# A change to a kernel

A Trainium2 kernel in raw Bass. Each change is traced through the code before it is run; then its result is given, and at the end why.

## The inputs

From the reference program:

~~~python
kernel_name = 'mk_adj_preln_d1_adj_r2_d87f23'
_drawn_inputs = setup_inputs
def setup_inputs(seed: int=0):
    np.random.seed(seed)
    _w = jnp.asarray
    def _rec_inputs():
        import jax
        import jax.numpy as jnp
        _gk = jax.random.key(seed)
        x = -0.0002928 + 1 * jax.random.normal(jax.random.fold_in(_gk, 1), (4096, 512), jnp.float32)
        _a = jax.random.bernoulli(jax.random.fold_in(_gk, 2), 0.000976562, (4096, 4096))
        _a = jnp.logical_or(_a, jnp.swapaxes(_a, -1, -2))
        _a = jnp.logical_or(_a, jnp.eye(4096, dtype=bool))
        _af = _a.astype(jnp.float32)
        adj = _af
        return (x, adj)
    x, adj = _rec_inputs()
    def _L0_gnn_setup():
        import jax, jax.numpy as jnp
        import numpy as np
        import math
        SENT_DIM = 512
        N_SENT = 2048
        key = jax.random.key(seed)
        ks = jax.random.split(key, 8)
        D = SENT_DIM
        s = 1.0 / math.sqrt(D)
        return {'sent_embed': jax.random.normal(ks[0], (N_SENT, D), dtype=jnp.float32), 'adj_tensor': jax.random.randint(ks[1], (N_SENT, N_SENT), 0, 2).astype(jnp.float32), 'W_q': jax.random.uniform(ks[2], (D, D), jnp.float32, -s, s), 'b_q': jax.random.uniform(ks[3], (D,), jnp.float32, -s, s), 'W_k': jax.random.uniform(ks[4], (D, D), jnp.float32, -s, s), 'b_k': jax.random.uniform(ks[5], (D,), jnp.float32, -s, s), 'W_v': jax.random.uniform(ks[6], (D, D), jnp.float32, -s, s), 'b_v': jax.random.uniform(ks[7], (D,), jnp.float32, -s, s)}
    _L0_gnn_all = _L0_gnn_setup()
    _L0_gnn_in = {k: v for k, v in _L0_gnn_all.items() if k in ('W_q', 'b_q', 'W_k', 'b_k', 'W_v', 'b_v')}
    del _L0_gnn_all
    return {'x': x, 'adj': adj, 'L0_gnn_W_q': _L0_gnn_in['W_q'], 'L0_gnn_b_q': _L0_gnn_in['b_q'], 'L0_gnn_W_k': _L0_gnn_in['W_k'], 'L0_gnn_b_k': _L0_gnn_in['b_k'], 'L0_gnn_W_v': _L0_gnn_in['W_v'], 'L0_gnn_b_v': _L0_gnn_in['b_v']}
def setup_inputs(seed=0):
    import zlib
    import numpy as np
    out = dict(_drawn_inputs(seed))
    spreads = {}
    factors = {'L0_gnn_W_q': 5.579,
     'L0_gnn_b_q': 8.0,
     'L0_gnn_W_k': 5.623,
     'L0_gnn_b_k': 8.0,
     'L0_gnn_b_v': 3.31}
    for name, (base, spread) in spreads.items():
        noise = np.random.default_rng([zlib.crc32(name.encode()), seed]).standard_normal(out[name].shape)
        drawn = base * np.exp(spread * noise) if base else spread * noise
        out[name] = jnp.asarray(drawn.astype(out[name].dtype))
    for name, factor in factors.items():
        out[name] = (out[name] * factor).astype(out[name].dtype)
    return out
~~~

## The kernel

This version passes the check below. Parts that the changes do not touch are left out, as marked.

~~~python
from contextlib import ExitStack
import concourse.bass as bass
from concourse import mybir
# ... lines 4 to 9 stand in the diff
ABSMAX = bass.bass_isa.ReduceOp.absmax
P = 128
NODES = 4096
DIM = 512
KC = DIM // P
TILES = NODES // P
# ... lines 16 to 21 stand in the diff
EPS = 1e-5
SCALE = 1.0 / DIM ** 0.5
MASKED = -10000.0
LOWEST = -3.0e38
TINY = 1e-30
EXPONENT = 0x7F800000
HEADROOM = 16.0
P_SCALE = 16384.0
def adj_preln_attention(nc, x, adj, wq, bq, wk, bk, wv, bv, out):
    ctx = ExitStack()
    with ctx:
        def sb(name, shape, dt):
            return ctx.enter_context(nc.sbuf_tensor(name, shape, dt))
        def pb(name, shape, dt=F32):
            return ctx.enter_context(nc.psum_tensor(name, shape, dt))
        def sem(name):
            return ctx.enter_context(nc.semaphore(name))
        hT_hi = sb("hT_hi", [P, KC, NODES], F16)
        hT_lo = sb("hT_lo", [P, KC, NODES], F16)
        rows = sb("rows", [P, TILES, DIM], F32)
        v_pair = rows[:, :, :].bitcast(F16)
# ... lines 43 to 58 stand in the diff
        run_max = [sb(f"run_max{u}", [P, CHUNKS], F32) for u in range(2)]
        neg_max = [sb(f"neg_max{u}", [P, 1], F32) for u in range(2)]
        sums = [sb(f"sums{u}", [P, CHUNKS], F32) for u in range(2)]
        bv_all = sb("bv_all", [P, DIM], F32)
        row_sum = sb("row_sum", [P, 1], F32)
        row_inv = sb("row_inv", [P, 1], F32)
        row_out = [sb(f"row_out{u}", [P, 1], F32) for u in range(2)]
        mag_v = sb("mag_v", [P, KC], F32)
        mag_m = sb("mag_m", [P, KC + 1], F32)
        mag = [mag_v, mag_m]
        mag_all = [sb("mag_all_v", [P, KC], F32), sb("mag_all_m", [P, KC + 1], F32)]
        top = [sb(f"top{k}", [P, 1], F32) for k in range(2)]
        up = [sb(f"up{k}", [P, 1], F32) for k in range(2)]
        up_inv = [sb(f"up_inv{k}", [P, 1], F32) for k in range(2)]
        gain = sb("gain", [P, 1], F32)
        neg_gain = sb("neg_gain", [P, 1], F32)
        gain_inv = sb("gain_inv", [P, 1], F32)
        masked_at = sb("masked_at", [P, 1], F32)
        out_gain = sb("out_gain", [P, 1], F32)
        bq_bk = sb("bq_bk", [P, 1], F32)
        b_cols = sb("b_cols", [P, 2, KC], F32)
        zeros = sb("zeros", [P, P], F32)
        stats = sb("stats", [P, GROUP, 6], F32)
        mean_var = sb("mean_var", [P, GROUP, 2], F32)
        mean = sb("mean", [P, TILES], F32)
        var_eps = sb("var_eps", [P, TILES], F32)
        root = sb("root", [P, TILES], F32)
        rstd = sb("rstd", [P, TILES], F32)
        newton = sb("newton", [P, GROUP], F32)
        half = KC * DIM
        wv_sb = ring[0][:, 0:half].rearrange("p (k n) -> p k n", k=KC)
        wk_sb = ring[0][:, half:2 * half].rearrange("p (k n) -> p k n", k=KC)
        wq_sb = ring[1][:, 0:half].rearrange("p (k n) -> p k n", k=KC)
        wvT = ring[1][:, half:2 * half].bitcast(F16).rearrange("p (s k n) -> p s k n", s=2, k=KC)
        wvT_hi, wvT_lo = wvT[:, 0], wvT[:, 1]
# ... lines 94 to 113 stand in the diff
            wvT_scaled_hi wvT_scaled_lo m_scaled_hi m_scaled_lo u_scaled
            stats_ready aggregated var_ready root_ready inv_root newton_seq rstd_ready
            normed hT_ready hT_hi_ready hT_lo_ready dots_done
# ... lines 117 to 128 stand in the diff
            def back(self, k=1):
                d = self.u - k
                return At(self.half + d // 2, d % 2)
        def known(v):
            return isinstance(v, int)
        def tile_in(g, j):
            return At(g * (GROUP // 2) + j // 2, j % 2)
        def after(eng, name, value):
            s = S[name] if isinstance(name, str) else name
            if not known(value) or value > 0:
                eng.wait_ge(s, value)
        def wide(ap3, n):
            if known(n):
                return ap3[:, :, n * P:(n + 1) * P]
            return ap3[:, :, bass.ds(n * P, P)]
        def cols(ap3, k, n):
            if known(n):
                return ap3[:, k, n * P:(n + 1) * P]
            return ap3[:, k, bass.ds(n * P, P)]
        def tile_of(ap3, n, a, b):
# ... lines 149 to 154 stand in the diff
            sp.dma_start(wv_sb, wv.rearrange("(k p) n -> p k n", p=P)).then_inc(S["wv_loaded"], 16)
            sp.dma_start(bv_all[:, :], bv.rearrange("(o n) -> o n", o=1).partition_broadcast(P)
                         .rearrange("p o n -> p (o n)")).then_inc(S["bv_loaded"], 16)
            for j, b in enumerate((bq, bk)):
                sp.dma_start(b_cols[:, j, :], b.rearrange("(k p) -> p k", p=P),
                             allow_slow_non_contiguous=True).then_inc(S["bias_loaded"], 16)
            sp.dma_start(wq_sb, wq.rearrange("(k p) n -> p k n", p=P)).then_inc(S["wqk_loaded"], 16)
            sp.dma_start(wk_sb, wk.rearrange("(k p) n -> p k n", p=P)).then_inc(S["wqk_loaded"], 16)
            x_groups = x.rearrange("(g t p) d -> g p t d", t=GROUP, p=P)
            sp.dma_start(rows[:, 0:GROUP, :], x_groups[0]).then_inc(S["x_loaded"], 16)
            with sp.Fori(1, GROUPS - 1) as g:
                first = sp.snap(g * GROUP)
                sp.wait_ge(S["x_loaded"], 16 * g)
                sp.dma_start(rows[:, bass.ds(first, GROUP), :],
                             x_groups[bass.ds(g, 1)].rearrange("o p t d -> (o p) t d")
                             ).then_inc(S["x_loaded"], 16)
            sp.wait_ge(S["x_loaded"], 16 * (GROUPS - 1))
            after(sp, "m_scaled_lo", KC)
            sp.dma_start(rows[:, TILES - GROUP:TILES, :], x_groups[GROUPS - 1]).then_inc(S["x_loaded"], 16)
            def start(n):
                return n * P if known(n) else sp.snap(n * P)
            def load_adj(at, row, q):
                w = NODES // QUARTERS
                sp.dma_start(ring[at.u][:, q * w:(q + 1) * w],
                             adj[bass.ds(row, P), q * w:(q + 1) * w]).then_inc(adj_loaded[at.u][q], 16)
            for q in range(QUARTERS):
                load_adj(At(0, 0), 0, q)
            def step(at, has_next=True, stores=True, prev=True, reload=True):
                row, row_back, row_next = start(at.n - 2), start(at.n - 1), start(at.n + 1)
                for q in range(QUARTERS):
                    if has_next:
                        if prev:
                            after(sp, "p_ready", CHUNKS * at.back().n + 2 * q + 2)
                        load_adj(at.back(-1), row_next, q)
# ... lines 189 to 201 stand in the diff
            step(At(1, 1))
            with sp.Fori(2, TILES // 2 - 1) as i:
                step(At(i, 0))
                step(At(i, 1))
            last = TILES // 2 - 1
            step(At(last, 0))
# ... lines 208 to 215 stand in the diff
            nc.gpsimd.memset(zeros[:, :], 0.0).then_inc(S["zeros_ready"], 1)
            pool.wait_ge(S["ident_zero"], 1)
            nc.gpsimd.affine_select(out=ident[:, :], in_=ident[:, :], compare_op=ALU.not_equal, fill=1.0,
                                    base=0, pattern=[[-1, P]], channel_multiplier=1
                                    ).then_inc(S["ident_ready"], 1)
            for k in range(2):
                after(pool, "mag_ready", k + 1)
                nc.gpsimd.partition_all_reduce(mag_all[k][:, :], mag[k][:, :], P, ABSMAX
                                               ).then_inc(S["mag_reduced"], 1)
            def low_v(at):
                after(pool, "v_copied", at.n + 1)
                nc.gpsimd.tensor_tensor(tile_of(v_pair, at.n, DIM, 2 * DIM), v_f32[at.u][:, :],
                                        tile_of(v_pair, at.n, 0, DIM), ALU.subtract
                                        ).then_inc(S["v_lo_ready"], 1)
            with pool.Fori(0, TILES // 2) as i:
# ... lines 231 to 233 left out
        def _(pe):
            pe.wait_ge(S["ident_ready"], 1)
            pe.wait_ge(S["wv_loaded"], 16)
            for k in range(KC):
                for e in range(KC):
                    mm = pe.transpose(wvT_bank[k][:, e, :], wv_sb[:, e, k * P:(k + 1) * P], ident[:, :])
# ... lines 240 to 262 stand in the diff
                                      ident[:, :])
                mm.then_inc(S["hT_ready"], 1)
            def project_v(at):
                after(pe, "hT_lo_ready", at.n + 1)
                after(pe, "v_copied", at.n - 1)
                for k in range(KC):
                    for j, (a, b) in enumerate(((hT_hi, wvT_hi), (hT_hi, wvT_lo), (hT_lo, wvT_hi))):
                        mm = pe.matmul(v_bank[at.u][:, :], cols(a, k, at.n), b[:, k, :],
                                       start=(k == 0 and j == 0), stop=(k == KC - 1 and j == 2))
                mm.then_inc(S["v_ready"], 1)
            def fold_t(at):
                after(pe, "t_copied", at.n)
                for k in range(KC):
                    for j, (a, b) in enumerate(((hT_hi, m_hi), (hT_hi, m_lo), (hT_lo, m_hi))):
                        mm = pe.matmul(t_bank[:, :], cols(a, k, at.n), b[:, k, :],
                                       start=(k == 0 and j == 0), stop=(k == KC - 1 and j == 2))
                mm.then_inc(S["t_ready"], 1)
            def transpose_t(at):
                after(pe, "t_copied", at.n + 1)
                after(pe, "tT_lo_ready", at.n)
                for k in range(KC):
                    mm = pe.transpose(tT_bank[:, k, :], t_rows[:, k * P:(k + 1) * P], ident[:, :])
                mm.then_inc(S["tT_ready"], 1)
            def scores(at, c):
                if c == 0:
                    after(pe, "tT_lo_ready", at.n + 1)
                after(pe, "scored", CHUNKS * at.n + c - 1)
                span = slice(c * CHUNK, (c + 1) * CHUNK)
                for k in range(KC):
                    for j, (a, b) in enumerate(((tT_hi, hT_hi), (tT_hi, hT_lo), (tT_lo, hT_hi))):
# ... lines 293 to 312 stand in the diff
            def step(at, own=True, prev=True, older=True, fold=True):
# ... lines 314 to 321 stand in the diff
                        weigh_v(at.back(), c - 1)
                    if c == 2 and fold:
                        fold_t(at.back(-1))
                    if c == 3 and fold:
                        transpose_t(at.back(-1))
# ... lines 327 to 339 stand in the diff
                group(g)
# ... lines 341 to 347 stand in the diff
                step(At(i, 0))
                step(At(i, 1))
            last = TILES // 2 - 1
            step(At(last, 0))
            step(At(last, 1), fold=False)
            step(At(last + 1, 0), own=False, fold=False)
            weigh_v(At(last, 1), CHUNKS - 1)
        @block.scalar
        def _(act):
# ... lines 357 to 359 left out
            for k in range(KC):
                after(act, "wvT_ready", k + 1)
                nc.scalar.activation(wvT_hi[:, k, :], flat(wvT_bank[k]), ACT.Copy, scale=up[0][:, 0:1]
                                     ).then_inc(S["wvT_scaled_hi"], 1)
            def square_root(g):
                after(act, "var_ready", g + 1)
                span = slice(g * GROUP, (g + 1) * GROUP) if known(g) else bass.ds(g * GROUP, GROUP)
# ... lines 367 to 375 stand in the diff
                                     ).then_inc(S["hT_hi_ready"], 1)
            def copy_v(at):
                after(act, "v_ready", at.n + 1)
                nc.scalar.copy(tile_of(v_pair, at.n, 0, DIM), v_bank[at.u][:, :])
                after(act, "v_lo_ready", at.n - 1)
                nc.scalar.copy(v_f32[at.u][:, :], v_bank[at.u][:, :]).then_inc(S["v_copied"], 1)
            def high_m(k):
# ... lines 383 to 396 stand in the diff
                        high_t(At(0, 0))
            def high_t(at):
                after(act, "tT_ready", at.n + 1)
                nc.scalar.copy(tT_hi[at.u][:, :, :], tT_bank[:, :, :]).then_inc(S["tT_hi_ready"], 1)
# ... lines 401 to 422 stand in the diff
            group(GROUPS - 1, roots=False, own_t=True)
            copy_v(tile_in(GROUPS - 1, GROUP - 1))
            step(At(0, 0), prev=False)
            step(At(0, 1))
            with act.Fori(1, TILES // 2 - 1) as i:
                step(At(i, 0))
                step(At(i, 1))
            last = TILES // 2 - 1
            step(At(last, 0))
            step(At(last, 1), fold=False)
            step(At(last + 1, 0), fold=False)
        @block.vector
        def _(dve):
            v = nc.vector
            seq = [0]
            def link(ins):
                seq[0] += 1
                ins.then_inc(S["scale_seq"], 1)
                dve.wait_ge(S["scale_seq"], seq[0])
            def flat(ap3):
                return ap3.rearrange("p k n -> p (k n)")
            def magnitude(k):
                after(dve, "mag_reduced", k + 1)
                link(v.tensor_reduce(top[k][:, :], mag_all[k][:, :], AX_X, ALU.max))
                link(v.tensor_scalar(top[k][:, :], top[k][:, :], TINY, None, ALU.max))
                link(v.tensor_scalar(up_inv[k][:, :].bitcast(I32), top[k][:, :].bitcast(I32), EXPONENT, None,
                                     ALU.bitwise_and))
                link(v.tensor_scalar(up_inv[k][:, :], up_inv[k][:, :], 1.0 / HEADROOM, None, ALU.mult))
                v.reciprocal(up[k][:, :], up_inv[k][:, :]).then_inc(S["scales_ready"], 1)
                after(dve, "scales_ready", k + 1)
            def row_stats(n, j):
                v.bn_stats(stats[:, j, :], tile_of(rows, n, 0, DIM)).then_inc(S["stats_ready"], 1)
            def aggregate(j):
                v.bn_aggr(mean_var[:, j, :], stats[:, j, :]).then_inc(S["aggregated"], 1)
            def group_span(g):
                return slice(g * GROUP, (g + 1) * GROUP) if known(g) else bass.ds(g * GROUP, GROUP)
            def group_var(g):
                after(dve, "aggregated", GROUP * g + GROUP)
                v.tensor_copy(mean[:, group_span(g)], mean_var[:, :, 0])
                v.tensor_scalar(var_eps[:, group_span(g)], mean_var[:, :, 1], EPS, None, ALU.add
                                ).then_inc(S["var_ready"], 1)
            def group_rstd(g):
                r, span = rstd[:, group_span(g)], group_span(g)
                after(dve, "root_ready", g + 1)
                v.reciprocal(r, root[:, span]).then_inc(S["inv_root"], 1)
                after(dve, "inv_root", g + 1)
                v.tensor_tensor(newton[:, :], r, r, ALU.mult).then_inc(S["newton_seq"], 1)
                after(dve, "newton_seq", 2 * g + 1)
                v.scalar_tensor_tensor(out=newton[:, :], in0=newton[:, :], scalar=-0.5, in1=var_eps[:, span],
                                       op0=ALU.mult, op1=ALU.mult).then_inc(S["newton_seq"], 1)
                after(dve, "newton_seq", 2 * g + 2)
                v.scalar_tensor_tensor(out=r, in0=newton[:, :], scalar=1.5, in1=r,
                                       op0=ALU.add, op1=ALU.mult).then_inc(S["rstd_ready"], 1)
            def normalise(at):
                n = slice(at.n, at.n + 1) if known(at.n) else bass.ds(at.n, 1)
                after(dve, "hT_ready", at.n - 1)
                after(dve, "dots_done", at.n - 1)
                v.tensor_scalar(normal[at.u][:, :], tile_of(rows, at.n, 0, DIM), mean[:, n], rstd[:, n],
                                ALU.subtract, ALU.mult).then_inc(S["normed"], 1)
            def largest(dst, src):
                return v.tensor_reduce(dst, src, AX_X, ALU.max, apply_absolute_value=True)
            dve.wait_ge(S["zeros_ready"], 1)
            dve.wait_ge(S["bias_loaded"], 32)
            for j, w in enumerate((b_wide, bk_wide)):
                for k in range(KC):
                    v.tensor_scalar(w[:, k, :], zeros[:, :], b_cols[:, j, k:k + 1], None, ALU.add
                                    ).then_inc(S["wide_ready"], 1)
            dve.wait_ge(S["wv_loaded"], 16)
            for k in range(KC):
                last = largest(mag_v[:, k:k + 1], wv_sb[:, k, :])
            last.then_inc(S["mag_ready"], 1)
            magnitude(0)
            v.tensor_scalar(out_gain[:, :], up_inv[0][:, :], 1.0 / P_SCALE, None, ALU.mult)
            for k in range(KC):
                after(dve, "wvT_scaled_hi", k + 1)
                v.scalar_tensor_tensor(out=wvT_lo[:, k, :], in0=flat(wvT_bank[k]), scalar=up[0][:, 0:1],
                                       in1=wvT_hi[:, k, :], op0=ALU.mult, op1=ALU.subtract
                                       ).then_inc(S["wvT_scaled_lo"], 1)
            for g in range(2):
                after(dve, "x_loaded", 16 * g + 16)
                for j in range(GROUP):
                    row_stats(GROUP * g + j, j)
                    after(dve, "stats_ready", GROUP * g + j + 1)
                    aggregate(j)
                group_var(g)
# ... lines 508 to 533 stand in the diff
                at_n = slice(at.n, at.n + 1) if known(at.n) else bass.ds(at.n, 1)
                v.scalar_tensor_tensor(out=dot_waste[:, :], in0=normal[at.u][:, :], scalar=0.0,
                                       in1=w_all[:, :], op0=ALU.max, op1=ALU.mult,
                                       accum_out=s_all[:, at_n]).then_inc(S["dots_done"], 1)
            def low_h(at):
                after(dve, "hT_hi_ready", at.n + 1)
# ... lines 540 to 545 stand in the diff
                                       in1=m_hi[:, k, :], op0=ALU.mult, op1=ALU.subtract
                                       ).then_inc(S["m_scaled_lo"], 1)
            def group(g, stats_too=True, roots=True, own_m=False, own_t=False, more=True):
                for j in range(GROUP):
                    at = tile_in(g, j)
                    if stats_too:
# ... lines 552 to 559 stand in the diff
                            after(dve, "stats_ready", at.n + 2 * GROUP + 1)
                        normalise(at.back(-1))
                    if stats_too:
                        aggregate(j)
# ... lines 564 to 570 stand in the diff
                    if own_t and j == 2:
                        low_t(At(0, 0))
                if stats_too:
                    group_var(g + 2)
            def copy_t(at):
                after(dve, "t_ready", at.n + 1)
                after(dve, "tT_ready", at.n)
                v.tensor_tensor(t_rows[:, :], t_bank[:, :], u_all[:, :], ALU.add).then_inc(S["t_copied"], 1)
            def copy_s(at):
                col = s_all[:, at.n:at.n + 1] if known(at.n) else s_all[:, bass.ds(at.n, 1)]
                v.tensor_copy(s_tile[at.u][:, :], col).then_inc(S["s_tile_ready"], 1)
            def low_t(at):
                after(dve, "tT_hi_ready", at.n + 1)
                v.tensor_tensor(tT_lo[at.u][:, :, :], tT_bank[:, :, :], tT_hi[at.u][:, :, :], ALU.subtract
                                ).then_inc(S["tT_lo_ready"], 1)
            def mask(at, c):
                g = CHUNKS * at.n + c
                part = ring[at.u][:, c * CHUNK:(c + 1) * CHUNK]
# ... lines 589 to 591 left out
                if c % 2 == 0:
                    after(dve, adj_loaded[at.u][c // 2], 16 * at.half + 16)
                v.scalar_tensor_tensor(out=part, in0=z_bank[c % 2][:, :], scalar=s_tile[at.u][:, 0:1], in1=part,
                                       op0=ALU.add, op1=ALU.mult).then_inc(S["scored"], 1)
                after(dve, "scored", g + 1)
                v.tensor_scalar(penalty[c % 2][:, :], part, 0.0, masked_at[:, 0:1], ALU.is_equal, ALU.mult
# ... lines 598 to 603 left out
                v.tensor_tensor_reduce(out=part, in0=part, in1=penalty[c % 2][:, :], scale=1.0, scalar=start,
                                       op0=ALU.add, op1=ALU.max, accum_out=run_max[at.u][:, c:c + 1]
                                       ).then_inc(S["masked"], 1)
            def finish_max(at):
                after(dve, "masked", CHUNKS * at.n + CHUNKS)
# ... lines 609 to 618 stand in the diff
                after(dve, "sum_ready", at.n + 1)
                v.reciprocal(row_inv[:, :], row_sum[:, :]).then_inc(S["inv_ready"], 1)
                after(dve, "inv_ready", at.n + 1)
# ... lines 622 to 649 stand in the diff
                        low_t(at.back(-1))
# ... lines 651 to 657 stand in the diff
            group(GROUPS - 2, stats_too=False)
            group(GROUPS - 1, stats_too=False, roots=False, own_t=True, more=False)
            after(dve, "dots_done", TILES)
            v.tensor_scalar(s_all[:, :], s_all[:, :], bq_bk[:, 0:1], up[1][:, 0:1], ALU.add, ALU.mult
                            ).then_inc(S["s_all_ready"], 1)
            dve.wait_ge(S["s_all_ready"], 1)
            copy_s(At(0, 0))
            dve.wait_ge(S["bv_loaded"], 16)
            after(dve, "v_lo_ready", TILES)
            step(At(0, 0), prev=False, older=False)
# ... lines 668 to 670 left out
            with dve.Fori(2, TILES // 2 - 1) as i:
                step(At(i, 0))
                step(At(i, 1))
            last = TILES // 2 - 1
            step(At(last, 0))
            step(At(last, 1), fold=False)
            step(At(last + 1, 0), own=False, fold=False)
            finish(At(last, 1))
_INS = ["x", "adj", "L0_gnn_W_q", "L0_gnn_b_q", "L0_gnn_W_k", "L0_gnn_b_k", "L0_gnn_W_v", "L0_gnn_b_v"]
def kernel(**inputs):
# ... lines 681 to 690 left out
    out = nc.dram_tensor("out", (NODES, DIM), F32, kind="ExternalOutput").ap()
# ... lines 692 to 694 left out
~~~

## The check

Each version is built for the chip and then run in the instruction-level simulator with its race detector on. The run must end, and the outputs must be finite and agree with the reference within bounds. A version can fail by a data race, a semaphore race, a deadlock, NaN or inf, wrong values, a read of memory that it has not written, or a refusal by the build. The simulator fills memory that was never written with NaN and refuses most reads of bytes that still belong to an earlier tile.

## Change 1, to the kernel above

~~~diff
--- before.py
+++ after.py
@@ -4,6 +4,7 @@
 F32 = mybir.dt.float32
 F16 = mybir.dt.float16
 I32 = mybir.dt.int32
+U32 = mybir.dt.uint32
 ALU = mybir.AluOpType
 ACT = mybir.ActivationFunctionType
 AX_X = mybir.AxisListType.X
@@ -16,6 +17,8 @@
 CHUNK = 512
 CHUNKS = NODES // CHUNK
 BLOCKS = CHUNK // P
+SQ = 32
+QUADS = P // SQ
 QUARTERS = 4
 GROUP = 4
 GROUPS = TILES // GROUP
@@ -43,16 +46,16 @@
         ring = [sb(f"ring{u}", [P, NODES], F32) for u in range(2)]
         m_hi = sb("m_hi", [P, KC, DIM], F16)
         m_lo = sb("m_lo", [P, KC, DIM], F16)
-        probs = [sb(f"probs{u}", [P, CHUNK], F32) for u in range(2)]
-        pT_hi = [sb(f"pT_hi{u}", [P, BLOCKS, P], F16) for u in range(2)]
-        pT_lo = [sb(f"pT_lo{u}", [P, BLOCKS, P], F16) for u in range(2)]
+        p_pair = [sb(f"p_pair{u}", [P, CHUNK, 2], F16) for u in range(2)]
+        p_turned = [sb(f"p_turned{u}", [P, CHUNK, 2], F16) for u in range(2)]
+        pT_pair = [sb(f"pT_pair{u}", [P, BLOCKS, P, 2], F16) for u in range(2)]
         penalty = [sb(f"penalty{u}", [P, CHUNK], F32) for u in range(2)]
         tT_hi = [sb(f"tT_hi{u}", [P, KC, P], F16) for u in range(2)]
         tT_lo = [sb(f"tT_lo{u}", [P, KC, P], F16) for u in range(2)]
         t_rows = sb("t_rows", [P, DIM], F32)
         u_all = sb("u_all", [P, DIM], F32)
-        x_again = [sb(f"x_again{u}", [P, DIM], F32) for u in range(2)]
-        o_rows = [sb(f"o_rows{u}", [P, DIM], F32) for u in range(2)]
+        x_again = sb("x_again", [P, DIM], F32)
+        o_rows = sb("o_rows", [P, DIM], F32)
         ident = sb("ident", [P, P], F32)
         s_all = sb("s_all", [P, TILES], F32)
         s_tile = [sb(f"s_tile{u}", [P, 1], F32) for u in range(2)]
@@ -94,20 +97,22 @@
         m_f32 = rows[:, TILES - GROUP:TILES, :]
         w_all = penalty[0]
         dot_waste = penalty[1]
-        b_wide, bk_wide = (x_again[u][:, :].rearrange("p (k n) -> p k n", k=KC) for u in range(2))
-        normal = x_again
-        v_f32 = o_rows
+        def as_rows(pair):
+            return pair[:, :, :].rearrange("p c s -> p (c s)").bitcast(F32)
+        b_wide, bk_wide = (as_rows(b).rearrange("p (k n) -> p k n", k=KC) for b in p_turned)
+        normal = [as_rows(b) for b in p_turned]
+        v_f32 = [as_rows(b) for b in p_pair]
         z_bank = [pb(f"z{u}", [P, CHUNK]) for u in range(2)]
-        pT_bank = [pb(f"pT{u}", [P, BLOCKS, P]) for u in range(2)]
+        p_bank = [pb(f"p{u}", [P, CHUNK]) for u in range(2)]
         o_bank = [pb(f"o{u}", [P, DIM]) for u in range(2)]
         t_bank = pb("t", [P, DIM])
         tT_bank = pb("tT", [P, KC, P])
-        wvT_bank = [pT_bank[0][:, :, :], pT_bank[1][:, :, :],
-                    t_bank[:, :].rearrange("p (k n) -> p k n", k=KC), tT_bank[:, :, :]]
-        m_bank = [b.rearrange("p k n -> p (k n)") for b in wvT_bank]
-        hT_bank = pT_bank
+        hT_bank = [b[:, :].rearrange("p (k n) -> p k n", k=KC) for b in p_bank]
+        wvT_bank = hT_bank + [t_bank[:, :].rearrange("p (k n) -> p k n", k=KC), tT_bank[:, :, :]]
+        u_bank, w_bank, bq_bk_bank = o_bank[0][:, :], o_bank[1][:, :], z_bank[0][:, 0:1]
+        m_bank = [z_bank[1][:, :], t_bank[:, :], tT_bank[:, :, :].rearrange("p k n -> p (k n)"), o_bank[0][:, :]]
         v_bank = z_bank
-        names = """wv_loaded wqk_loaded bias_loaded bv_loaded x_loaded x_back_a x_back_b
+        names = """wv_loaded wqk_loaded bias_loaded bv_loaded x_loaded x_back stored
             ident_zero ident_ready zeros_ready
             wvT_ready wide_ready m_ready bias_products_ready
             m_copied u_copied w_copied bqbk_copied mag_ready mag_reduced scale_seq scales_ready
@@ -117,12 +122,10 @@
             v_ready v_copied v_lo_ready s_all_ready
             t_ready t_copied tT_ready tT_hi_ready tT_lo_ready s_tile_ready
             z_ready scored penalised masked max_ready
-            p_ready pT_ready pT_hi_ready pT_lo_ready o_ready pv_done
+            p_ready p_hi_ready p_lo_ready turned moved_by_vector moved_by_scalar pv_done
             sum_ready inv_ready row_out_ready o_scaled finished""".split()
         S = {n: sem(n) for n in names}
         adj_loaded = [[sem(f"adj_loaded{u}{q}") for q in range(QUARTERS)] for u in range(2)]
-        x_back = [S["x_back_a"], S["x_back_b"]]
-        stored = [sem("stored_a"), sem("stored_b")]
         class At:
             def __init__(self, half, u):
                 self.half, self.u, self.n = half, u, half * 2 + u
@@ -149,6 +152,15 @@
             if known(n):
                 return ap3[:, n, a:b]
             return ap3[:, bass.ds(n, 1), a:b].rearrange("p o d -> p (o d)")
+        def quadrant_moves(copy, u, targets):
+            for p in targets:
+                for q in range(QUADS):
+                    src = p_turned[u][q * SQ:(q + 1) * SQ, :, :].rearrange(
+                        "c (m b a) s -> c m b (a s)", m=BLOCKS, b=QUADS)[:, :, p, :]
+                    dst = pT_pair[u][p * SQ:(p + 1) * SQ, :, q * SQ:(q + 1) * SQ, :].rearrange(
+                        "c m a s -> c m (a s)")
+                    ins = copy(dst, src)
+            return ins
         block = ctx.enter_context(nc.Block())
         @block.sync
         def _(sp):
@@ -189,13 +201,12 @@
                     if q == 1 and stores:
                         done = at.back(2)
                         after(sp, "finished", done.n + 1)
-                        sp.dma_start(out[bass.ds(row, P), :], o_rows[done.u][:, :]).then_inc(stored[done.u], 16)
+                        sp.dma_start(out[bass.ds(row, P), :], o_rows[:, :]).then_inc(S["stored"], 16)
                     if q == 2 and reload:
                         m = at.back()
-                        after(sp, "finished", m.n - 1)
-                        sp.dma_start(x_again[m.u][:, :], x[bass.ds(row_back, P), :]).then_inc(x_back[m.u], 16)
+                        after(sp, "finished", m.n)
+                        sp.dma_start(x_again[:, :], x[bass.ds(row_back, P), :]).then_inc(S["x_back"], 16)
             after(sp, "v_ready", TILES)
-            after(sp, "dots_done", TILES)
             step(At(0, 0), prev=False, stores=False, reload=False)
             step(At(0, 1), stores=False)
             step(At(1, 0))
@@ -208,8 +219,7 @@
             step(At(last, 1), has_next=False)
             step(At(last + 1, 0), has_next=False)
             step(At(last + 1, 1), has_next=False, reload=False)
-            for u in range(2):
-                sp.wait_ge(stored[u], 16 * (TILES // 2))
+            after(sp, "stored", 16 * TILES)
         @block.gpsimd
         def _(pool):
             nc.gpsimd.memset(ident[:, :], 0.0).then_inc(S["ident_zero"], 1)
@@ -240,23 +250,24 @@
                 mm.then_inc(S["wvT_ready"], 1)
             pe.wait_ge(S["wqk_loaded"], 32)
             pe.wait_ge(S["wide_ready"], 2 * KC)
-            for dst, lhs, rhs in ((o_bank[0], b_wide, wk_sb), (o_bank[1], bk_wide, wq_sb)):
+            for dst, lhs, rhs in ((u_bank, b_wide, wk_sb), (w_bank, bk_wide, wq_sb)):
                 for e in range(KC):
-                    pe.matmul(dst[:, :], lhs[:, e, :], rhs[:, e, :], start=(e == 0), stop=(e == KC - 1))
+                    pe.matmul(dst, lhs[:, e, :], rhs[:, e, :], start=(e == 0), stop=(e == KC - 1))
             for e in range(KC):
-                mm = pe.matmul(z_bank[0][:, 0:1], bk_wide[:, e, :], b_cols[:, 0, e:e + 1],
+                mm = pe.matmul(bq_bk_bank, bk_wide[:, e, :], b_cols[:, 0, e:e + 1],
                                start=(e == 0), stop=(e == KC - 1))
             mm.then_inc(S["bias_products_ready"], 1)
-            for d in range(KC):
-                after(pe, "wvT_scaled_lo", d + 1)
+            def product_m(d):
+                if d == 1:
+                    after(pe, "wvT_scaled_lo", KC)
+                if d == KC - 1:
+                    after(pe, "u_copied", 1)
                 for e in range(KC):
                     mm = pe.matmul(m_bank[d], wq_sb[:, e, d * P:(d + 1) * P], wk_sb[:, e, :],
                                    start=(e == 0), stop=(e == KC - 1))
                 mm.then_inc(S["m_ready"], 1)
             def transpose_h(at):
                 after(pe, "normed", at.n + 1)
-                if known(at.n):
-                    after(pe, "m_copied", min(at.n + 1, 2))
                 after(pe, "hT_lo_ready", at.n - 1)
                 for k in range(KC):
                     mm = pe.transpose(hT_bank[at.u][:, k, :], normal[at.u][:, k * P:(k + 1) * P],
@@ -293,20 +304,18 @@
                         mm = pe.matmul(z_bank[c % 2][:, :], a[at.u][:, k, :], b[:, k, span],
                                        start=(k == 0 and j == 0), stop=(k == KC - 1 and j == 2))
                 mm.then_inc(S["z_ready"], 1)
-            def transpose_p(at, c):
-                after(pe, "p_ready", CHUNKS * at.n + c + 1)
-                after(pe, "pT_lo_ready", CHUNKS * at.n + c - 1)
-                for b in range(BLOCKS):
-                    mm = pe.transpose(pT_bank[c % 2][:, b, :], probs[c % 2][:, b * P:(b + 1) * P], ident[:, :])
-                mm.then_inc(S["pT_ready"], 1)
             def weigh_v(at, c):
+                if c == 0 and known(at.n) and at.n == 0:
+                    after(pe, "v_lo_ready", TILES)
                 if c == 0:
                     after(pe, "o_scaled", at.n - 1)
-                after(pe, "pT_lo_ready", CHUNKS * at.n + c + 1)
+                after(pe, "moved_by_vector", CHUNKS * at.n + c + 1)
+                after(pe, "moved_by_scalar", CHUNKS * at.n + c + 1)
                 for b in range(BLOCKS):
                     j = c * BLOCKS + b
-                    for s, (a, off) in enumerate(((pT_hi, 0), (pT_hi, DIM), (pT_lo, 0))):
-                        mm = pe.matmul(o_bank[at.u][:, :], a[c % 2][:, b, :], v_pair[:, j, off:off + DIM],
+                    for s, (part, off) in enumerate(((0, 0), (0, DIM), (1, 0))):
+                        mm = pe.matmul(o_bank[at.u][:, :], pT_pair[c % 2][:, b, :, part],
+                                       v_pair[:, j, off:off + DIM],
                                        start=(c == 0 and b == 0 and s == 0),
                                        stop=(c == CHUNKS - 1 and b == BLOCKS - 1 and s == 2))
                 mm.then_inc(S["pv_done"], 1)
@@ -314,8 +323,6 @@
                 for c in range(CHUNKS):
                     if own:
                         scores(at, c)
-                    if prev:
-                        transpose_p(at.back(), c)
                     if c == 0 and older:
                         weigh_v(at.back(2), CHUNKS - 1)
                     if c > 0 and prev:
@@ -327,13 +334,20 @@
             def group(g, fold=False):
                 for j in range(GROUP):
                     at = tile_in(g, j)
-                    transpose_h(at)
+                    if not (known(at.n) and at.n <= 1):
+                        transpose_h(at)
                     if not (known(at.n) and at.n == 0):
                         project_v(at.back())
                     if fold and j == 0:
                         fold_t(At(0, 0))
                     if fold and j == 1:
                         transpose_t(At(0, 0))
+            product_m(0)
+            product_m(1)
+            transpose_h(At(0, 0))
+            product_m(2)
+            transpose_h(At(0, 1))
+            product_m(3)
             after(pe, "bqbk_copied", 1)
             group(0)
             with pe.Fori(1, GROUPS - 1) as g:
@@ -341,7 +355,7 @@
             after(pe, "m_scaled_lo", KC)
             group(GROUPS - 1, fold=True)
             project_v(tile_in(GROUPS - 1, GROUP - 1))
-            after(pe, "v_lo_ready", TILES)
+            after(pe, "v_copied", TILES)
             step(At(0, 0), prev=False, older=False)
             step(At(0, 1), older=False)
             with pe.Fori(1, TILES // 2 - 1) as i:
@@ -367,9 +381,6 @@
                 nc.scalar.activation(root[:, span], var_eps[:, span], ACT.Sqrt).then_inc(S["root_ready"], 1)
             square_root(0)
             square_root(1)
-            for d in range(KC):
-                after(act, "m_ready", d + 1)
-                nc.scalar.copy(m_f32[:, d, :], m_bank[d]).then_inc(S["m_copied"], 1)
             def high_h(at):
                 after(act, "hT_ready", at.n + 1)
                 nc.scalar.activation(wide(hT_hi, at.n), hT_bank[at.u][:, :, :], ACT.Relu
@@ -383,14 +394,18 @@
                 after(act, "scales_ready", 2)
                 nc.scalar.activation(m_hi[:, k, :], m_f32[:, k, :], ACT.Copy, scale=up[1][:, 0:1]
                                      ).then_inc(S["m_scaled_hi"], 1)
+            def copy_m(d):
+                after(act, "m_ready", d + 1)
+                nc.scalar.copy(m_f32[:, d, :], m_bank[d]).then_inc(S["m_copied"], 1)
             def group(g, roots=True, own_m=False, own_t=False):
                 for j in range(GROUP):
                     at = tile_in(g, j)
-                    high_h(at)
+                    if not (known(at.n) and at.n <= 1):
+                        high_h(at)
+                    if own_m:
+                        high_m(j)
                     if not (known(at.n) and at.n == 0):
                         copy_v(at.back())
-                    if own_m:
-                        high_m(j)
                     if j == 0 and roots:
                         square_root(g + 1)
                     if own_t and j == 2:
@@ -401,22 +416,36 @@
             def exp(at, c):
                 if c == 0:
                     after(act, "max_ready", at.n + 1)
-                after(act, "pT_ready", CHUNKS * at.n + c - 1)
-                nc.scalar.activation(probs[c % 2][:, :], ring[at.u][:, c * CHUNK:(c + 1) * CHUNK], ACT.Exp,
+                after(act, "p_lo_ready", CHUNKS * at.n + c - 1)
+                nc.scalar.activation(p_bank[c % 2][:, :], ring[at.u][:, c * CHUNK:(c + 1) * CHUNK], ACT.Exp,
                                      bias=neg_max[at.u][:, 0:1], scale=gain[:, 0:1],
                                      accum_out=sums[at.u][:, c:c + 1]).then_inc(S["p_ready"], 1)
             def high_p(at, c):
-                after(act, "pT_ready", CHUNKS * at.n + c + 1)
+                after(act, "p_ready", CHUNKS * at.n + c + 1)
+                after(act, "turned", CHUNKS * at.n + c - 1)
+                nc.scalar.mul(p_pair[c % 2][:, :, 0], p_bank[c % 2][:, :], P_SCALE
+                              ).then_inc(S["p_hi_ready"], 1)
+            def move_p(at, c):
+                after(act, "turned", CHUNKS * at.n + c + 1)
                 after(act, "pv_done", CHUNKS * at.n + c - 1)
-                nc.scalar.mul(pT_hi[c % 2][:, :, :], pT_bank[c % 2][:, :, :], P_SCALE
-                              ).then_inc(S["pT_hi_ready"], 1)
+                quadrant_moves(nc.scalar.copy, c % 2, (0, 1)).then_inc(S["moved_by_scalar"], 1)
             def step(at, prev=True, fold=True):
                 for c in range(CHUNKS):
                     if c == 4 and fold:
                         high_t(at.back(-1))
                     if prev:
                         exp(at.back(), c)
+                        if c:
+                            move_p(at.back(), c - 1)
                         high_p(at.back(), c)
+                if prev:
+                    move_p(at.back(), CHUNKS - 1)
+            copy_m(0)
+            copy_m(1)
+            high_h(At(0, 0))
+            copy_m(2)
+            high_h(At(0, 1))
+            copy_m(3)
             group(0, roots=False, own_m=True)
             with act.Fori(1, GROUPS - 1) as g:
                 group(g)
@@ -508,26 +537,12 @@
             group_rstd(0)
             group_rstd(1)
             dve.wait_ge(S["bias_products_ready"], 1)
-            after(dve, "rstd_ready", 1)
+            after(dve, "rstd_ready", 2)
             normalise(At(0, 0))
-            v.tensor_copy(w_all[:, :], o_bank[1][:, :]).then_inc(S["w_copied"], 1)
-            v.tensor_copy(bq_bk[:, :], z_bank[0][:, 0:1]).then_inc(S["bqbk_copied"], 1)
-            v.tensor_copy(u_all[:, :], o_bank[0][:, :]).then_inc(S["u_copied"], 1)
-            dve.wait_ge(S["u_copied"], 1)
-            largest(mag_m[:, KC:KC + 1], u_all[:, :])
-            for k in range(KC):
-                after(dve, "m_copied", k + 1)
-                last = largest(mag_m[:, k:k + 1], m_f32[:, k, :])
-            link(last)
-            v.tensor_scalar(mag_m[:, KC:KC + 1], mag_m[:, KC:KC + 1], 1.0 / DIM, None, ALU.mult
-                            ).then_inc(S["mag_ready"], 1)
-            magnitude(1)
-            link(v.tensor_scalar(gain[:, :], up_inv[1][:, :], SCALE, None, ALU.mult))
-            v.tensor_scalar(neg_gain[:, :], gain[:, :], -1.0, None, ALU.mult)
-            link(v.reciprocal(gain_inv[:, :], gain[:, :]))
-            v.tensor_scalar(masked_at[:, :], gain_inv[:, :], MASKED, None, ALU.mult)
-            v.tensor_scalar(u_all[:, :], u_all[:, :], up[1][:, 0:1], None, ALU.mult
-                            ).then_inc(S["u_scaled"], 1)
+            normalise(At(0, 1))
+            v.tensor_copy(w_all[:, :], w_bank).then_inc(S["w_copied"], 1)
+            v.tensor_copy(bq_bk[:, :], bq_bk_bank).then_inc(S["bqbk_copied"], 1)
+            v.tensor_copy(u_all[:, :], u_bank).then_inc(S["u_copied"], 1)
             def row_dot(at):
                 after(dve, "normed", at.n + 1)
                 after(dve, "dots_done", at.n)
@@ -540,6 +555,19 @@
                 v.scalar_tensor_tensor(out=wide(hT_lo, at.n), in0=hT_bank[at.u][:, :, :], scalar=0.0,
                                        in1=wide(hT_hi, at.n), op0=ALU.max, op1=ALU.subtract
                                        ).then_inc(S["hT_lo_ready"], 1)
+            def largest_m(k):
+                after(dve, "m_copied", k + 1)
+                return largest(mag_m[:, k:k + 1], m_f32[:, k, :])
+            def scale_m():
+                v.tensor_scalar(mag_m[:, KC:KC + 1], mag_m[:, KC:KC + 1], 1.0 / DIM, None, ALU.mult
+                                ).then_inc(S["mag_ready"], 1)
+                magnitude(1)
+                link(v.tensor_scalar(gain[:, :], up_inv[1][:, :], SCALE, None, ALU.mult))
+                v.tensor_scalar(neg_gain[:, :], gain[:, :], -1.0, None, ALU.mult)
+                link(v.reciprocal(gain_inv[:, :], gain[:, :]))
+                v.tensor_scalar(masked_at[:, :], gain_inv[:, :], MASKED, None, ALU.mult)
+                v.tensor_scalar(u_all[:, :], u_all[:, :], up[1][:, 0:1], None, ALU.mult
+                                ).then_inc(S["u_scaled"], 1)
             def low_m(k):
                 after(dve, "m_scaled_hi", k + 1)
                 v.scalar_tensor_tensor(out=m_lo[:, k, :], in0=m_f32[:, k, :], scalar=up[1][:, 0:1],
@@ -552,8 +580,9 @@
                         if j == 0:
                             after(dve, "x_loaded", 16 * g + 48)
                         row_stats(at.n + 2 * GROUP, j)
-                    low_h(at)
-                    if j < GROUP - 1 or more:
+                    if not (known(at.n) and at.n <= 1):
+                        low_h(at)
+                    if (j < GROUP - 1 or more) and not (known(at.n) and at.n == 0):
                         if j == GROUP - 1:
                             after(dve, "rstd_ready", g + 2)
                         if stats_too:
@@ -564,7 +593,12 @@
                     row_dot(at)
                     if j == 1 and roots:
                         group_rstd(g + 1)
-                    if own_m:
+                    if own_m and j == 0:
+                        scale_m()
+                    if own_m and j == 1:
+                        low_m(0)
+                        low_m(1)
+                    if own_m and j > 1:
                         low_m(j)
                     if own_t and j == 1:
                         copy_t(At(0, 0))
@@ -609,10 +643,21 @@
                 v.tensor_scalar(neg_max[at.u][:, :], run_max[at.u][:, CHUNKS - 1:CHUNKS], neg_gain[:, 0:1], None,
                                 ALU.mult).then_inc(S["max_ready"], 1)
             def low_p(at, c):
-                after(dve, "pT_hi_ready", CHUNKS * at.n + c + 1)
-                v.scalar_tensor_tensor(out=pT_lo[c % 2][:, :, :], in0=pT_bank[c % 2][:, :, :], scalar=P_SCALE,
-                                       in1=pT_hi[c % 2][:, :, :], op0=ALU.mult, op1=ALU.subtract
-                                       ).then_inc(S["pT_lo_ready"], 1)
+                after(dve, "p_hi_ready", CHUNKS * at.n + c + 1)
+                v.scalar_tensor_tensor(out=p_pair[c % 2][:, :, 1], in0=p_bank[c % 2][:, :], scalar=P_SCALE,
+                                       in1=p_pair[c % 2][:, :, 0], op0=ALU.mult, op1=ALU.subtract
+                                       ).then_inc(S["p_lo_ready"], 1)
+            def turn_p(at, c):
+                g = CHUNKS * at.n + c
+                after(dve, "p_lo_ready", g + 1)
+                after(dve, "moved_by_scalar", g - 1)
+                after(dve, "moved_by_vector", g - 1)
+                v.transpose(p_turned[c % 2][:, :, :].rearrange("p c s -> p (c s)").bitcast(U32),
+                            p_pair[c % 2][:, :, :].rearrange("p c s -> p (c s)").bitcast(U32)
+                            ).then_inc(S["turned"], 1)
+                after(dve, "turned", g + 1)
+                after(dve, "pv_done", g - 1)
+                quadrant_moves(v.tensor_copy, c % 2, (2, 3)).then_inc(S["moved_by_vector"], 1)
             def row_gain(at):
                 after(dve, "p_ready", CHUNKS * at.n + CHUNKS)
                 v.tensor_reduce(row_sum[:, :], sums[at.u][:, :], AX_X, ALU.add).then_inc(S["sum_ready"], 1)
@@ -622,28 +667,29 @@
                 v.tensor_tensor(row_out[at.u][:, :], row_inv[:, :], out_gain[:, :], ALU.mult
                                 ).then_inc(S["row_out_ready"], 1)
             def finish(at):
-                after(dve, stored[at.u], 16 * at.half)
+                after(dve, "stored", 16 * at.n)
                 after(dve, "row_out_ready", at.n + 1)
                 after(dve, "pv_done", CHUNKS * at.n + CHUNKS)
-                v.scalar_tensor_tensor(out=o_rows[at.u][:, :], in0=o_bank[at.u][:, :],
+                v.scalar_tensor_tensor(out=o_rows[:, :], in0=o_bank[at.u][:, :],
                                        scalar=row_out[at.u][:, 0:1], in1=bv_all[:, :],
                                        op0=ALU.mult, op1=ALU.add).then_inc(S["o_scaled"], 1)
-                after(dve, x_back[at.u], 16 * at.half + 16)
+                after(dve, "x_back", 16 * at.n + 16)
                 after(dve, "o_scaled", at.n + 1)
-                v.scalar_tensor_tensor(out=o_rows[at.u][:, :], in0=o_rows[at.u][:, :], scalar=0.0,
-                                       in1=x_again[at.u][:, :], op0=ALU.max, op1=ALU.add
+                v.scalar_tensor_tensor(out=o_rows[:, :], in0=o_rows[:, :], scalar=0.0,
+                                       in1=x_again[:, :], op0=ALU.max, op1=ALU.add
                                        ).then_inc(S["finished"], 1)
             def step(at, own=True, prev=True, fold=True, older=True):
                 for c in range(CHUNKS):
                     if c == 3 and fold:
                         copy_t(at.back(-1))
                         copy_s(at.back(-1))
+                    if prev:
+                        low_p(at.back(), c)
+                        turn_p(at.back(), c)
                     if own:
                         mask(at, c)
                         if c == CHUNKS - 1:
                             finish_max(at)
-                    if prev:
-                        low_p(at.back(), c)
                     if c == 1 and older:
                         finish(at.back(2))
                     if c == 4 and fold:
@@ -651,7 +697,14 @@
                 if prev:
                     row_gain(at.back())
             dve.wait_ge(S["w_copied"], 1)
-            dve.wait_ge(S["u_scaled"], 1)
+            dve.wait_ge(S["u_copied"], 1)
+            largest(mag_m[:, KC:KC + 1], u_all[:, :])
+            largest_m(0)
+            largest_m(1)
+            low_h(At(0, 0))
+            largest_m(2)
+            low_h(At(0, 1))
+            link(largest_m(3))
             group(0, roots=False, own_m=True)
             with dve.Fori(1, GROUPS - 2) as g:
                 group(g)
~~~

### Trace

Step 1. The hunks, in order.
- `U32`, `SQ = 32` and `QUADS = 4` are new.
- `probs`, `pT_hi` and `pT_lo` become `p_pair`, `p_turned` and `pT_pair`. `x_again` and `o_rows` become single buffers.
- Aliases: `b_wide`, `bk_wide` and `normal` move onto `p_turned`, and `v_f32` onto `p_pair`. PSUM `pT` becomes `p_bank`. `m_bank` becomes z1, t, tT, o0.
- Semaphores: `x_back`, `stored`, `p_hi_ready`, `p_lo_ready`, `turned` and `moved_by_*` are new.
- `quadrant_moves` is new.
- SP: single-buffer store and reload.
- PE: `product_m` is interleaved with the first two `transpose_h`, `transpose_p` goes, and `weigh_v` reads `pT_pair`.
- ACT: `copy_m`, exp into PSUM, `high_p`, `move_p`.
- DVE: tiles 0 and 1 are normalised early, `largest_m`, `scale_m`, new guards in `group`, `turn_p`, single-buffer `finish`.

Step 2. Space. Per partition, the old probs/pT set took 4096+2048+2048 and x_again/o_rows took 8192, 16384 in all. The new set is p_pair 4096, p_turned 4096, pT_pair 4096, x_again 2048, o_rows 2048, again 16384. PSUM stays at z2 + p2 + o2 + t + tT = 8 banks. Nothing grows.

Step 3. Aliases at the start. `normalise(At(0, 0))` overwrites `p_turned[0]`, which held `b_wide`. DVE first passes `dve.wait_ge(S["bias_products_ready"], 1)`, which fires after the last product using `bk_wide`, and matmuls complete in program order. `normalise(At(0, 1))` reads rstd column 1, and `after(dve, "rstd_ready", 2)` covers it. Both writes are ordered.

Step 4. PSUM reuse at the start.
- `product_m(0)` writes z1, untouched until then.
- `product_m(1)` writes t after `wvT_scaled_lo` reaches 4. By then ACT and DVE have read all four wvT banks, so p0 and tT are free too.
- `product_m(3)` writes o0 after `u_copied`.
- `project_v(0)` writes z0 after `bqbk_copied`.
- `project_v(1)` writes z1 after `hT_lo_ready` >= 2. DVE's `low_h(At(0, 1))` follows `largest_m(2)`, which waited for `m_copied` >= 3, so z1 has been read.
No bank is shared unordered here.

Step 5. Can the new prologue stall? PE: product 0, 1, transpose tile 0 (normed 1), product 2, transpose tile 1 (normed 2), product 3. ACT: m0, m1, high_h 0, m2, high_h 1, m3, the same order. DVE: largest 0, 1, low_h 0, largest 2, low_h 1, largest 3. In `group(0)`, ACT's `high_m(0)` waits for `scales_ready` 2; DVE reaches `scale_m()` at j=0 after `row_dot(0)`, which needs nothing from `high_m`. At j=1 DVE wants `m_scaled_hi` 1 and 2; ACT issues `high_m(1)` at j=1 before `copy_v(0)`. No cycle appears.

Step 6. The guard in DVE `group`. In program text, before the change:
`row_stats(at.n + 2 * GROUP, j)`, `low_h(at)`, then under `if j < GROUP - 1 or more:` come `after(dve, "stats_ready", at.n + 2 * GROUP + 1)` (inside `if stats_too`) and `normalise(at.back(-1))`. One level out follows `if stats_too: aggregate(j)`.
The new condition adds `and not (known(at.n) and at.n == 0)`. That skips `normalise(1)`, already issued, but the `stats_ready` wait is indented under the same condition. Does tile 0 lose it?

Step 7. By hand, `group(0, roots=False, own_m=True)`, j=0, at.n=0, stats_too=True:
- `x_loaded` >= 48 is waited for.
- `row_stats(8, 0)`: `v.bn_stats(stats[:, 0, :], ...)` increments `stats_ready` from 8 to 9.
- `low_h` is skipped, because at.n <= 1.
- The whole guarded block is skipped, because at.n == 0. The wait `stats_ready >= 9` is not issued.
- `aggregate(0)`: `v.bn_aggr(mean_var[:, 0, :], stats[:, 0, :])` reads the six values just written.
The two instructions are adjacent on DVE with no wait between them. The Vector-engine page of the Trainium skill says the pipeline drain does not make a same-engine read after write safe, and that a semaphore is needed. The code itself waits on `stats_ready` between these two instructions in the earlier `for g in range(2)` loop. No line replaces the lost wait.

Step 8. Are other trips affected? At j=1, at.n=1, the condition holds and `stats_ready` >= 10 is waited for; j=2 waits for 11, j=3 for 12. In the Fori, `at.n` is not a known integer, so the guard is true. Only `aggregate(0)` of group 2 is exposed, once, on every build. Its possible damage is stale statistics for tile 8.

Step 9. The P transposition. A 32x32 block transpose gives p_turned[q*32+c, blk*32+a] = P[q*32+a, blk*32+c]. With blk = m*4+p, `quadrant_moves` puts it at pT_pair[p*32+c, m, q*32+a], which is key p*32+c of block m and row q*32+a. `part` 0 or 1 selects hi or lo. The map is right. The moves have one input each, so the two-input quadrant rule does not bear on them.

Step 10. Ordering of the P buffers. `exp` c waits for `p_lo_ready` of c-2 before rewriting its bank, and `high_p` c waits for `turned` of c-2. `turn_p` waits for both moves of c-2, and both movers wait for `pv_done` of c-2. `weigh_v` waits for both moved counts. DVE's c-th turn needs ACT's move of c-2, and ACT issues move c-1 before high_p c, so the chain advances. `p_pair` was `v_f32`; DVE waits for `v_lo_ready` at TILES before the first `max_ready`, which gates exp and hence `high_p`. These close.

Step 11. Single output buffer. `finish(n)` waits for `stored` >= 16n, and store n waits for `finished` >= n+1. The reload of tile m waits for `finished` >= m, and `finish(m)` waits for 16m+16. One DMA per semaphore is in flight at a time, so each count is unambiguous.

Step 12. Weighing. The removed dependency in steps 6 and 7 is certain and occurs early, in the first trip of DVE `group(0)`, before attention begins. The race detector should report `bn_aggr` reading `stats[:, 0, :]` against the preceding `bn_stats`. The remaining changes trace clean, and no build refusal is visible in the printed operands. The forecast is a data race; the doubt left is whether the detector is strict for neighbours on one queue, and the kernel's many same-engine waits suggest that it is.

Verdict before the run: it fails with a data race (chance of passing: 9 in 100).

### Result

The version failed with a data race.

~~~text
RaceCondition: Single-core race (core 0)
READ(stats) without proper synchronization with prior op WRITE(stats) which is DVE instruction #63, but this READ is only synchronized with DVE instructions through #62.
Prior Instruction I-3451 : DVE BNStats wait:S[x_loaded]>=48 out=[dt.float32@stats_set:[[24, 128], [1, 6]]] in=[dt.float32@rows_set+4096:[[16384, 128], [1, 512]]]  update:S[stats_ready]++1
Current Instruction I-3452 : DVE BNStatsAggregate out=[dt.float32@mean_var_set:[[8, 128], [1, 2]]] in=[dt.float32@stats_set:[[24, 128], [1, 6]]]  update:S[aggregated]++1
~~~

## Trying a fix

Step 7 found this fault: the READ of `stats` in I-3452 is `aggregate(0)`, and DVE instruction #63, I-3451, is its `bn_stats`. The repair must supply `stats_ready` >= 9 whether or not `normalise` runs, so the wait moves beside `aggregate(j)`.

~~~diff
--- before.py
+++ after.py
@@ -586,8 +586,7 @@
                         if j == GROUP - 1:
                             after(dve, "rstd_ready", g + 2)
-                        if stats_too:
-                            after(dve, "stats_ready", at.n + 2 * GROUP + 1)
                         normalise(at.back(-1))
                     if stats_too:
+                        after(dve, "stats_ready", at.n + 2 * GROUP + 1)
                         aggregate(j)
                     row_dot(at)
~~~

Every `aggregate(j)` in `group` now follows a wait for its own `row_stats`: 9 for tile 8, and the same counts as before elsewhere. `normalise` touches no byte of `stats`, so it can run ahead of the wait. The producer is already issued on DVE, so no deadlock arises, and no space is added. The remaining risk is a second fault in the new P path that this early stop hid; its counts trace clean, which makes a pass likely. Chance of passing: 82 in 100.

The patched version passed the check.

The run confirms that `aggregate(0)` now has its wait and that the version passes the whole check; it was not run on a chip. The patch cures the fault and adds no order beyond what the read needs: it lets `normalise` go ahead of the wait, and keeps the rest of the change. Another place would be just after `row_stats`. No run tested the hunks of the P path one by one.

## Why change 1 failed

The deciding rule is on the Trainium skill's Vector-engine page: the drain does not make a same-engine read after write safe, and stale reads were measured on trn2. Before the change, the wait ahead of `normalise` also protected the pair, as that block ran for tile 0 too. A chip could therefore aggregate the row that tile 4 left and normalise tile 8 wrongly; not run.

The trace in hindsight. Steps 6 and 7 decided it: the wait was indented under a condition narrowed for another purpose. Step 8's "Only `aggregate(0)` of group 2 is exposed" recounts correctly: j = 1 to 3 still wait for 10, 11 and 12.

The doubt in step 12, whether the detector is strict for neighbours on one queue, is settled for a Vector write and the Vector read next to it: it is. The patched version moves only that wait and passes the check. The trace did not examine the removed `after(sp, "dots_done", TILES)`. `normal` no longer shares bytes with `x_again`, so the reload does not need that wait.

To carry over. When a change narrows a condition to skip one instruction, list every wait inside that block and find the instruction outside it that relied on each. On the Vector engine, a read of bytes that an earlier Vector instruction wrote needs a wait that covers that write, or an explicit drain, even when the two are neighbours in the queue.
